# A change to a kernel

A Trainium2 kernel in raw Bass. Each change is traced through the code before it is run; then its result is given, and at the end why.

## The kernel

This version passes the check below.

~~~python
import concourse.bass as bass
from concourse import mybir
from contextlib import ExitStack
P = 128
def rectangles(n):
    room = -(-n * (n - 1) // 2 // P) * P
    for rows in range(n, 0, -1):
        found, j1, at = [], n, 0
        while j1 > 1:
            for r in range(min(rows, j1 - 1), 0, -1):
                rest = (j1 - r) * (j1 - r - 1) // 2
                left, step = j1 - r - 1, max(r - 1, 1)
                least = (left // step) * step * (step - 1) // 2
                if at + r * (j1 - 1) + rest + least <= room:
                    break
            found.append((j1 - r, j1, at))
            at += r * (j1 - 1)
            j1 -= r
        if at <= room:
            return found, room
    raise ValueError(n)
def dlrm_tower(nc, cold_ids, hot_ids, dense, cold, hot, w_dense, w_pairs, b1, w2, b2, w3, out):
    fp32, fp32r, int32 = mybir.dt.float32, mybir.dt.float32r, mybir.dt.int32
    ACT, ALU = mybir.ActivationFunctionType, mybir.AluOpType
    D, B = dense.shape
    HOT = len(hot)
    NC = 1 + len(cold)
    N = NC + HOT
    H1, H2 = w2.shape[1] * P, w2.shape[2]
    M1 = H1 // P
    SIDES = 2
    SB = SIDES * P
    STEPS = B // SB
    RECTANGLES, PLACES = rectangles(N)
    C = PLACES // P
    S = 32
    Q = 4
    GROUPS = [range(q, min(q + Q, len(cold))) for q in range(0, len(cold), Q)]
    NG = len(GROUPS)
    CH = [t.shape[0] // P for t in hot]
    assert all(t.shape[0] % P == 0 for t in hot)
    LOTS, h = [], 0
    while h < HOT:
        n = 2 if h + 1 < HOT and CH[h + 1] == CH[h] else 1
        LOTS.append(range(h, h + n))
        h += n
    NL = len(LOTS)
    PIECES = []
    for lot, tables in enumerate(LOTS):
        ch = CH[tables[0]]
        for chunks in (range(0, ch // 2), range(ch // 2, ch)) if len(tables) > 1 else (range(ch),):
            PIECES.append((lot, chunks))
    NP = len(PIECES)
    LAST_PIECE = [max(n for n, (of, _) in enumerate(PIECES) if of == lot) for lot in range(NL)]
    RING = 3
    PIECE = max(len(chunks) * len(LOTS[lot]) for lot, chunks in PIECES) * SB
    NT = 3
    VISITS = [("hot", 0, 0), ("cold", 0, 0), ("hot", 0, 1), ("cold", 0, 1), ("hot", 0, 2), ("cold", 0, 2),
              ("hot", 0, 3), ("cold", 0, 3), ("cold", 0, 4), ("cold", 1, 0), ("hot", 0, 4), ("cold", 1, 1),
              ("cold", 1, 2), ("cold", 1, 3), ("cold", 1, 4)]
    assert len(VISITS) == SIDES * NG + NL
    BANK = [n % NT for n in range(len(VISITS))]
    PER_STEP = [BANK.count(k) for k in range(NT)]
    COLD_PER_STEP = [sum(BANK[n] == k for n, v in enumerate(VISITS) if v[0] == "cold") for k in range(NT)]
    def visits(i):
        return VISITS
    def visit(i, what, side, q):
        n = visits(i).index((what, side, q))
        k = BANK[n]
        return k, i * PER_STEP[k] + BANK[:n].count(k)
    def cold_filled(i, side, q):
        order = visits(i)
        n = order.index(("cold", side, q))
        k = BANK[n]
        return k, i * COLD_PER_STEP[k] + sum(BANK[m] == k for m in range(n + 1) if order[m][0] == "cold")
    ctx = ExitStack()
    with ctx:
        def sb(name, shape, dt=fp32):
            return ctx.enter_context(nc.sbuf_tensor(name, shape, dt))
        def pb(name, shape):
            return ctx.enter_context(nc.psum_tensor(name, shape, fp32))
        def sem(name):
            return ctx.enter_context(nc.semaphore(name))
        idx = sb("idx", [P, STEPS * SIDES, NC - 1], int32)
        rows = [sb(f"rows{s}", [P, NC - 1, D]) for s in range(SIDES)]
        dense_in = sb("dense_in", [P, SB])
        featT = [sb(f"featT{s}", [P, P * N + S]) for s in range(SIDES)]
        pairs = [sb(f"pairs{s}", [P, PLACES]) for s in range(SIDES)]
        denseT = sb("denseT", [P, SB])
        ident = sb("ident", [P, P])
        sizes = sorted(set(CH))
        row_no_int = sb("row_no_int", [P, sum(sizes)], int32)
        ids_wide = sb("ids_wide", [P, HOT, SB], int32)
        onehot = [sb(f"onehot{o}", [P, PIECE], fp32r) for o in range(RING)]
        table = [[sb(f"table{h}_{x}", [P, CH[h], D], fp32r) for x in ("high", "low")] for h in range(HOT)]
        wd = sb("wd", [P, H1])
        wp = sb("wp", [P, C, H1])
        w2s = sb("w2s", [P, M1, H2])
        w3s = sb("w3s", [P, H2])
        b1s = sb("b1s", [P, M1])
        b2s = sb("b2s", [P, H2])
        y_col = sb("y_col", [P, STEPS, SIDES])
        RAW_PLACES = 5
        RAW = max(max(CH) * D, H1)
        sizes_of = {"hid1": M1 * SB, "weighed": SIDES * H2, "pairsT": C * SB, "square": (N - 1) * S}
        arena = sb("arena", [P, max(RAW_PLACES * RAW, sum(sizes_of.values()))])
        raw = [arena[:, k * RAW:(k + 1) * RAW] for k in range(RAW_PLACES)]
        view, at = {}, 0
        for name, size in sizes_of.items():
            view[name] = arena[:, at:at + size]
            at += size
        hid1 = view["hid1"].rearrange("p (m b) -> p m b", b=SB)
        weighed = view["weighed"].rearrange("p (s h) -> p s h", h=H2)
        pairsT = view["pairsT"].rearrange("p (c b) -> p c b", b=SB)
        square = view["square"].rearrange("p (j i) -> p j i", i=S)
        bankT = [pb(f"bankT{k}", [P, 512]) for k in range(NT)]
        gram = pb("gram", [P, S, S])
        bankH = [pb(f"bankH{k}", [P, 512]) for k in range(2)]
        row_no_bank = pb("row_no", [P, sum(sizes), 1])
        row_no = row_no_bank[:, :, :]
        idx_loaded = sem("idx_loaded")
        ids_loaded = [sem(f"ids_loaded{lot}") for lot in range(NL)]
        dense_loaded = sem("dense_loaded")
        rows_loaded = [[sem(f"rows_loaded{s}_{q}") for q in range(NG)] for s in range(SIDES)]
        small_loaded = sem("small_loaded")
        raw_loaded = [sem(f"raw_loaded{k}") for k in range(RAW_PLACES)]
        high_ready = sem("high_ready")
        split_ready = sem("split_ready")
        wd_ready = sem("wd_ready")
        ident_zero = sem("ident_zero")
        ident_ready = sem("ident_ready")
        row_no_counted = sem("row_no_counted")
        row_no_ready = sem("row_no_ready")
        slack_ready = sem("slack_ready")
        bankT_full = [sem(f"bankT_full{k}") for k in range(NT)]
        bankT_free = [sem(f"bankT_free{k}") for k in range(NT)]
        onehot_ready = sem("onehot_ready")
        onehot_used = sem("onehot_used")
        denseT_ready = sem("denseT_ready")
        gram_full = sem("gram_full")
        square_ready = sem("square_ready")
        pairs_ready = sem("pairs_ready")
        pairsT_full = sem("pairsT_full")
        pairsT_ready = sem("pairsT_ready")
        hid1_full = sem("hid1_full")
        hid1_ready = sem("hid1_ready")
        hid2_full = sem("hid2_full")
        last_hid1_full = sem("last_hid1_full")
        last_hid1_ready = sem("last_hid1_ready")
        last_hid2_full = sem("last_hid2_full")
        biased = sem("biased")
        y_ready = sem("y_ready")
        y_stored = [sem(f"y_stored{k}") for k in range(2)]
        SMALL = 6
        block = ctx.enter_context(nc.Block())
        def by_sample(side):
            return featT[side][:, 0:P * N].rearrange("p (b n) -> p b n", n=N)
        def row_no_of(h, chunks):
            k = sum(size for size in sizes if size < CH[h])
            return row_no[:, k + chunks[0]:k + chunks[-1] + 1, :]
        def hidden1_at(m):
            return bankH[m // 2][:, (m % 2) * SB:(m % 2 + 1) * SB]
        def last_hidden1_at(side, m):
            if side == 0:
                return bankH[m % 2][:, m // 2 * P:(m // 2 + 1) * P]
            g = m % 2 * (S // 2) + m // 2 * (P // S)
            return gram[:, g:g + P // S, :].rearrange("p g j -> p (g j)")
        def hidden2_at(side):
            return bankH[0][:, side * H2:(side + 1) * H2]
        def wait(eng, semaphore, value):
            if not isinstance(value, int) or value > 0:
                eng.wait_ge(semaphore, value)
        @block.sync
        def _(sp):
            def load_raw(n):
                k = n % RAW_PLACES
                wait(sp, split_ready, n - RAW_PLACES + 1)
                sp.dma_start(raw[k][:, 0:CH[n] * D], hot[n].rearrange("(p c) d -> p (c d)", p=P))\
                  .then_inc(raw_loaded[k], 16)
            def load_dense(i):
                wait(sp, denseT_ready, i)
                sp.dma_start(dense_in[:, :], dense[:, i * SB:(i + 1) * SB]).then_inc(dense_loaded, 16)
            def load_ids(i, lot):
                wait(sp, onehot_ready, (i - 1) * NP + LAST_PIECE[lot] + 1 if i else 0)
                h0, h1 = LOTS[lot][0], LOTS[lot][-1] + 1
                sp.dma_start(ids_wide[:, h0:h1, :].rearrange("p h b -> p (h b)"),
                             hot_ids[i:i + 1, h0 * SB:h1 * SB].partition_broadcast(P)).then_inc(ids_loaded[lot], 16)
            def store(i):
                sp.wait_ge(y_ready, i + 2)
                sp.dma_start(out[i, :, :], y_col[:, i, :])\
                  .then_inc(y_stored[i % 2], 16)
            sp.dma_start(idx[:, :, :].rearrange("p t f -> p (t f)"), cold_ids).then_inc(idx_loaded, 16)
            load_ids(0, 0)
            load_raw(0)
            load_raw(1)
            load_ids(0, 1)
            load_raw(2)
            load_raw(3)
            load_dense(0)
            load_raw(4)
            for lot in range(2, NL):
                load_ids(0, lot)
            for n in range(RAW_PLACES, HOT):
                load_raw(n)
            sp.dma_start(wd[:, :], w_dense[:, 0, :]).then_inc(small_loaded, 16)
            wait(sp, split_ready, HOT - RAW_PLACES + 1)
            sp.dma_start(raw[HOT % RAW_PLACES][:, 0:H1], w_dense[:, 1, :]).then_inc(raw_loaded[HOT % RAW_PLACES], 16)
            for dst, src in ((wp[:, :, :], w_pairs), (w2s[:, :, :], w2), (w3s[:, :], w3), (b1s[:, :], b1), (b2s[:, :], b2)):
                sp.dma_start(dst, src).then_inc(small_loaded, 16)
            for i in range(1, STEPS):
                for lot in range(NL):
                    load_ids(i, lot)
                load_dense(i)
                if i > 1:
                    store(i - 2)
            store(STEPS - 2)
            store(STEPS - 1)
            for k in range(2):
                sp.wait_ge(y_stored[k], STEPS // 2 * 16)
        @block.gpsimd
        def _(pool):
            nc.gpsimd.memset(ident[:, :], 0.0).then_inc(ident_zero, 1)
            at = 0
            for size in sizes:
                nc.gpsimd.iota(row_no_int[:, at:at + size], [[1, size]], base=0, channel_multiplier=size)\
                  .then_inc(row_no_counted, 1)
                at += size
            pool.wait_ge(ident_zero, 1)
            nc.gpsimd.affine_select(out=ident[:, :], in_=ident[:, :], compare_op=ALU.not_equal, fill=1.0,
                                    base=0, pattern=[[-1, P]], channel_multiplier=1).then_inc(ident_ready, 1)
            pool.wait_ge(idx_loaded, 16)
            for i in range(STEPS):
                for side in range(SIDES):
                    for q, group in enumerate(GROUPS):
                        if i:
                            k, count = cold_filled(i - 1, side, q)
                            pool.wait_ge(bankT_full[k], count)
                        for slot in group:
                            nc.gpsimd.indirect_dma_start(
                                rows[side][:, slot, :], None, cold[slot][:, :],
                                bass.IndirectOffsetOnAxis(ap=idx[:, i * SIDES + side, slot:slot + 1], axis=0),
                            ).then_inc(rows_loaded[side][q], 16)
        @block.tensor
        def _(pe):
            def hot_piece(i, n):
                lot, chunks = PIECES[n]
                k, count = visit(i, "hot", 0, lot)
                begun = n > 0 and PIECES[n - 1][0] == lot
                if not begun:
                    wait(pe, bankT_free[k], count)
                pe.wait_ge(onehot_ready, i * NP + (n + 1))
                for t, h in enumerate(LOTS[lot]):
                    if isinstance(i, int) and i == 0:
                        pe.wait_ge(split_ready, h + 1)
                    o = bankT[k][:, t * SB:(t + 1) * SB]
                    for m, c in enumerate(chunks):
                        at = (m * len(LOTS[lot]) + t) * SB
                        for x in range(2):
                            last = nc.tensor.matmul(o, table[h][x][:, c, :], onehot[n % RING][:, at:at + SB],
                                                    start=not begun, stop=c == CH[h] - 1 and x == 1,
                                                    skip_group_check=True)
                            begun = True
                last.then_inc(onehot_used, 1)
            def hot_lot(i, lot):
                for n in range(NP):
                    if PIECES[n][0] == lot:
                        hot_piece(i, n)
            def transpose_group(i, side, q):
                k, before = visit(i, "cold", side, q)
                pe.wait_ge(rows_loaded[side][q], i * (16 * len(GROUPS[q])) + 16 * len(GROUPS[q]))
                wait(pe, bankT_free[k], before)
                for n, slot in enumerate(GROUPS[q]):
                    last = nc.tensor.transpose(bankT[k][:, n * P:(n + 1) * P], rows[side][:, slot, :], ident[:, :])
                last.then_inc(bankT_full[k], 1)
            def products(i, side, half):
                if half == 0:
                    upto = visits(i).index(("hot", 0, NL - 1) if side == 0 else ("cold", 1, NG - 1))
                    for k in range(NT):
                        pe.wait_ge(bankT_free[k], i * PER_STEP[k] + BANK[:upto + 1].count(k))
                    wait(pe, square_ready, i * SIDES + side)
                x = featT[side]
                for g in range(half * S // 2, (half + 1) * S // 2):
                    for a in range(P // S):
                        at = (a * S + g) * N
                        last = nc.tensor.matmul(gram[a * S:(a + 1) * S, g, 0:N - 1], x[:, at:at + S],
                                                x[:, at + 1:at + N], start=True, stop=True)
                if half == 1:
                    last.then_inc(gram_full, 1)
            def transpose_pairs(i, side):
                pe.wait_ge(pairs_ready, i * SIDES + (side + 1))
                if side == 0:
                    pe.wait_ge(y_ready, i + 1)
                for c in range(C):
                    last = nc.tensor.transpose(bankH[side][:, c * P:(c + 1) * P], pairs[side][:, c * P:(c + 1) * P],
                                               ident[:, :])
                last.then_inc(pairsT_full, 1)
            def layer1(i, m):
                if m == 0:
                    pe.wait_ge(pairsT_ready, i * SIDES + SIDES)
                    pe.wait_ge(denseT_ready, i + 1)
                o, w = hidden1_at(m), slice(m * P, (m + 1) * P)
                nc.tensor.matmul(o, wd[:, w], denseT[:, :], start=True, stop=False)
                for c in range(C):
                    last = nc.tensor.matmul(o, wp[:, c, w], pairsT[:, c, :], start=False, stop=c == C - 1)
                if m % 2:
                    last.then_inc(hid1_full, 1)
            def layer2(i, side, terms):
                for c in terms:
                    if side == 0 and c % 2 == 0:
                        pe.wait_ge(hid1_ready, i * 2 + (c // 2 + 1))
                    last = nc.tensor.matmul(hidden2_at(side), hid1[:, c, side * P:(side + 1) * P], w2s[:, c, :],
                                            start=c == 0, stop=c == M1 - 1)
                if M1 - 1 in terms:
                    last.then_inc(hid2_full, 1)
            def last_pairs(i, side):
                pe.wait_ge(bankT_free[side], (i + 1) * PER_STEP[side])
                pe.wait_ge(pairs_ready, i * SIDES + (side + 1))
                for c in range(C):
                    last = nc.tensor.transpose(bankT[side][:, c * P:(c + 1) * P],
                                               pairs[side][:, c * P:(c + 1) * P], ident[:, :])
                last.then_inc(pairsT_full, 1)
            def last_layer1(i, side):
                if side == 0:
                    pe.wait_ge(denseT_ready, i + 1)
                    pe.wait_ge(y_ready, i + 1)
                pe.wait_ge(pairsT_ready, i * SIDES + (side + 1))
                b = slice(side * P, (side + 1) * P)
                for m in range(M1):
                    if m > 1:
                        pe.wait_ge(last_hid1_ready, side * M1 + (m - 1))
                    o, w = last_hidden1_at(side, m), slice(m * P, (m + 1) * P)
                    nc.tensor.matmul(o, wd[:, w], denseT[:, b], start=True, stop=False)
                    for c in range(C):
                        last = nc.tensor.matmul(o, wp[:, c, w], pairsT[:, c, b], start=False, stop=c == C - 1)
                    last.then_inc(last_hid1_full, 1)
            def last_layer2(side):
                for c in range(M1):
                    pe.wait_ge(last_hid1_ready, side * M1 + (c + 1))
                    last = nc.tensor.matmul(bankT[2 - 2 * side][:, 0:H2], hid1[:, c, side * P:(side + 1) * P],
                                            w2s[:, c, :], start=c == 0, stop=c == M1 - 1)
                last.then_inc(last_hid2_full, 1)
            def step(i, first=False):
                b = i - 1
                hot_piece(i, 0)
                if not first:
                    products(b, 1, 0)
                hot_piece(i, 1)
                if not first:
                    products(b, 1, 1)
                transpose_group(i, 0, 0)
                hot_lot(i, 1)
                transpose_group(i, 0, 1)
                hot_lot(i, 2)
                if not first:
                    transpose_pairs(b, 0)
                transpose_group(i, 0, 2)
                if not first:
                    transpose_pairs(b, 1)
                hot_lot(i, 3)
                if not first:
                    layer1(b, 0)
                    layer1(b, 1)
                transpose_group(i, 0, 3)
                if not first:
                    layer1(b, 2)
                    layer1(b, 3)
                transpose_group(i, 0, 4)
                transpose_group(i, 1, 0)
                hot_lot(i, 4)
                transpose_group(i, 1, 1)
                if not first:
                    layer2(b, 0, range(M1 // 2))
                products(i, 0, 0)
                if not first:
                    layer2(b, 0, range(M1 // 2, M1))
                transpose_group(i, 1, 2)
                if not first:
                    layer2(b, 1, range(M1 // 2))
                products(i, 0, 1)
                if not first:
                    layer2(b, 1, range(M1 // 2, M1))
                transpose_group(i, 1, 3)
                transpose_group(i, 1, 4)
            for side in range(SIDES):
                pe.wait_ge(slack_ready, side + 1)
            pe.wait_ge(ident_ready, 1)
            step(0, first=True)
            pe.wait_ge(small_loaded, SMALL * 16)
            pe.wait_ge(wd_ready, 1)
            with pe.Fori(1, STEPS) as i:
                step(i)
            last = STEPS - 1
            last_pairs(last, 0)
            products(last, 1, 0)
            products(last, 1, 1)
            last_layer1(last, 0)
            last_pairs(last, 1)
            last_layer2(0)
            last_layer1(last, 1)
            last_layer2(1)
        @block.scalar
        def _(act):
            def high(n):
                k = n % RAW_PLACES
                act.wait_ge(raw_loaded[k], (n // RAW_PLACES + 1) * 16)
                nc.scalar.copy(table[n][0][:, :, :].rearrange("p c d -> p (c d)"), raw[k][:, 0:CH[n] * D])\
                  .then_inc(high_ready, 1)
            def copy_cold(i, side, q):
                k, count = cold_filled(i, side, q)
                act.wait_ge(bankT_full[k], count)
                group = GROUPS[q]
                nc.scalar.copy(by_sample(side)[:, :, 1 + group[0]:1 + group[-1] + 1].rearrange("p b n -> p n b"),
                               bankT[k][:, 0:len(group) * P].rearrange("p (n b) -> p n b", b=P)).then_inc(bankT_free[k], 1)
            def copy_hot(i, lot):
                k, _ = visit(i, "hot", 0, lot)
                if i and lot == 0:
                    act.wait_ge(gram_full, i * SIDES)
                act.wait_ge(onehot_used, i * NP + LAST_PIECE[lot] + 1)
                group, first = LOTS[lot], NC + LOTS[lot][0]
                src = bankT[k][:, 0:len(group) * SB].rearrange("p (n s b) -> p n s b", s=SIDES, b=P)
                for side in range(SIDES):
                    last = nc.scalar.copy(by_sample(side)[:, :, first:first + len(group)].rearrange("p b n -> p n b"),
                                          src[:, :, side, :])
                last.then_inc(bankT_free[k], 1)
            def place_dense(i):
                act.wait_ge(dense_loaded, i * 16 + 16)
                for side in range(SIDES):
                    nc.scalar.copy(by_sample(side)[:, :, 0], dense_in[:, side * P:(side + 1) * P])
            def copy_dense(i):
                nc.scalar.copy(denseT[:, :], dense_in[:, :]).then_inc(denseT_ready, 1)
            def copy_pairs(i, side):
                act.wait_ge(pairsT_full, i * SIDES + (side + 1))
                bank = bankT[side] if i == STEPS - 1 else bankH[side]
                nc.scalar.copy(pairsT[:, :, side * P:(side + 1) * P],
                               bank[:, 0:C * P].rearrange("p (c b) -> p c b", b=P)).then_inc(pairsT_ready, 1)
            def hidden1(i, half):
                act.wait_ge(hid1_full, i * 2 + (half + 1))
                for m in (2 * half, 2 * half + 1):
                    last = nc.scalar.activation(hid1[:, m, :], hidden1_at(m), ACT.Relu, bias=b1s[:, m:m + 1])
                last.then_inc(hid1_ready, 1)
            def last_hidden1(side):
                for m in range(M1):
                    act.wait_ge(last_hid1_full, side * M1 + (m + 1))
                    nc.scalar.activation(hid1[:, m, side * P:(side + 1) * P], last_hidden1_at(side, m), ACT.Relu,
                                         bias=b1s[:, m:m + 1]).then_inc(last_hid1_ready, 1)
            def step(i):
                b = i - 1
                copy_hot(i, 0)
                copy_cold(i, 0, 0)
                copy_hot(i, 1)
                copy_cold(i, 0, 1)
                copy_hot(i, 2)
                copy_pairs(b, 0)
                copy_cold(i, 0, 2)
                copy_pairs(b, 1)
                copy_hot(i, 3)
                place_dense(i)
                hidden1(b, 0)
                copy_cold(i, 0, 3)
                hidden1(b, 1)
                copy_dense(i)
                copy_cold(i, 0, 4)
                copy_cold(i, 1, 0)
                copy_hot(i, 4)
                copy_cold(i, 1, 1)
                copy_cold(i, 1, 2)
                copy_cold(i, 1, 3)
                copy_cold(i, 1, 4)
            for h in range(5):
                high(h)
            copy_hot(0, 0)
            copy_cold(0, 0, 0)
            place_dense(0)
            high(5)
            copy_hot(0, 1)
            copy_cold(0, 0, 1)
            for h in (6, 7, 8):
                high(h)
            copy_hot(0, 2)
            copy_cold(0, 0, 2)
            copy_hot(0, 3)
            copy_cold(0, 0, 3)
            copy_cold(0, 0, 4)
            copy_cold(0, 1, 0)
            copy_hot(0, 4)
            copy_cold(0, 1, 1)
            copy_cold(0, 1, 2)
            copy_cold(0, 1, 3)
            copy_cold(0, 1, 4)
            copy_dense(0)
            act.wait_ge(small_loaded, SMALL * 16)
            act.wait_ge(split_ready, HOT)
            act.wait_ge(wd_ready, 1)
            for i in range(1, STEPS):
                step(i)
            last = STEPS - 1
            copy_pairs(last, 0)
            last_hidden1(0)
            copy_pairs(last, 1)
            last_hidden1(1)
        @block.vector
        def _(dve):
            def low(n):
                k = n % RAW_PLACES
                dve.wait_ge(high_ready, n + 1)
                nc.vector.tensor_tensor(table[n][1][:, :, :].rearrange("p c d -> p (c d)"), raw[k][:, 0:CH[n] * D],
                                        table[n][0][:, :, :].rearrange("p c d -> p (c d)").bitcast(fp32), ALU.subtract)\
                  .then_inc(split_ready, 1)
            def piece(i, n):
                lot, chunks = PIECES[n]
                dve.wait_ge(ids_loaded[lot], i * 16 + 16)
                same = [m for m in range(n) if m % RING == n % RING]
                if same:
                    dve.wait_ge(onehot_used, i * NP + same[-1] + 1)
                elif i:
                    dve.wait_ge(onehot_used, (i - 1) * NP + max(m for m in range(NP) if m % RING == n % RING) + 1)
                h0, h1 = LOTS[lot][0], LOTS[lot][-1] + 1
                width = (h1 - h0) * SB
                shape = [P, len(chunks), width]
                made = onehot[n % RING][:, 0:len(chunks) * width].rearrange("p (c b) -> p c b", b=width)
                given = ids_wide[:, h0:h1, :].rearrange("p h b -> p (h b)").unsqueeze(1).broadcast_to(shape)
                nc.vector.tensor_tensor(made, given, row_no_of(h0, chunks).broadcast_to(shape), ALU.is_equal)\
                  .then_inc(onehot_ready, 1)
            def triangle(i, side):
                dve.wait_ge(gram_full, i * SIDES + (side + 1))
                wait(dve, pairs_ready, i * SIDES + side)
                nc.vector.transpose(square[:, :, :], gram[:, :, 0:N - 1].rearrange("p g j -> p j g"))\
                  .then_inc(square_ready, 1)
                wait(dve, pairsT_full, (i - 1) * SIDES + (side + 1))
                dve.wait_ge(square_ready, i * SIDES + (side + 1))
                for j0, j1, at in RECTANGLES:
                    width = j1 - 1
                    last = nc.vector.tensor_copy(
                        pairs[side][:, at:at + (j1 - j0) * width].rearrange("p (j i) -> p j i", i=width),
                        square[:, j0 - 1:j1 - 1, 0:width])
                last.then_inc(pairs_ready, 1)
            def results(i):
                dve.wait_ge(hid2_full, i * SIDES + SIDES)
                both = bankH[0][:, :].rearrange("p (s h) -> p s h", h=H2)
                nc.vector.tensor_tensor(both, both, b2s[:, :].unsqueeze(1).broadcast_to([P, SIDES, H2]), ALU.add)\
                  .then_inc(biased, 1)
                dve.wait_ge(biased, i + 1)
                for side in range(SIDES):
                    last = nc.vector.scalar_tensor_tensor(weighed[:, side, :], hidden2_at(side), 0.0, w3s[:, :],
                                                          ALU.max, ALU.mult, accum_out=y_col[:, i, side:side + 1])
                last.then_inc(y_ready, 1)
            def last_results(i, side):
                dve.wait_ge(last_hid2_full, side + 1)
                units = bankT[2 - 2 * side][:, 0:H2]
                nc.vector.tensor_tensor(units, units, b2s[:, :], ALU.add).then_inc(biased, 1)
                dve.wait_ge(biased, i + side + 1)
                last = nc.vector.scalar_tensor_tensor(weighed[:, side, :], units, 0.0, w3s[:, :], ALU.max, ALU.mult,
                                                      accum_out=y_col[:, i, side:side + 1])
                if side == SIDES - 1:
                    last.then_inc(y_ready, 1)
            for side in range(SIDES):
                nc.vector.memset(featT[side][:, P * N:P * N + S], 0.0).then_inc(slack_ready, 1)
            nc.vector.memset(y_col[:, :, :], 0.0).then_inc(y_ready, 1)
            dve.wait_ge(row_no_counted, len(sizes))
            nc.vector.tensor_copy(row_no, row_no_int[:, :].unsqueeze(2)).then_inc(row_no_ready, 1)
            dve.wait_ge(row_no_ready, 1)
            for n in range(RING):
                piece(0, n)
            for h in range(4):
                low(h)
            piece(0, 3)
            low(4)
            low(5)
            piece(0, 4)
            piece(0, 5)
            low(6)
            piece(0, 6)
            low(7)
            low(8)
            piece(0, 7)
            piece(0, 8)
            dve.wait_ge(raw_loaded[HOT % RAW_PLACES], HOT // RAW_PLACES * 16 + 16)
            dve.wait_ge(small_loaded, SMALL * 16)
            nc.vector.tensor_tensor(wd[:, :], wd[:, :], raw[HOT % RAW_PLACES][:, 0:H1], ALU.add).then_inc(wd_ready, 1)
            dve.wait_ge(wd_ready, 1)
            for n in range(RING):
                piece(1, n)
            triangle(0, 0)
            for i in range(1, STEPS):
                piece(i, RING)
                piece(i, RING + 1)
                triangle(i - 1, 1)
                for n in range(RING + 2, NP):
                    piece(i, n)
                if i < STEPS - 1:
                    for n in range(RING):
                        piece(i + 1, n)
                triangle(i, 0)
                results(i - 1)
            triangle(STEPS - 1, 1)
            for side in range(SIDES):
                last_results(STEPS - 1, side)
N_TABLES = 26
N_HOT = 9
def kernel(**inputs):
    import numpy as _np
    import concourse.bacc as _bacc
    from concourse import mybir as _mybir
    from concourse.bass_utils import run_bass_kernel_spmd as _run
    dense, ids = _np.asarray(inputs["r_dense_features"]), _np.asarray(inputs["ids"])
    tables = [_np.asarray(inputs[f"tbl_{f}"]) for f in range(N_TABLES)]
    w1, w2, w3 = (_np.asarray(inputs[n]) for n in ("W_top1", "W_top2", "W_top3"))
    b, d, n, h1, h2 = *dense.shape, N_TABLES + 1, w1.shape[1], w2.shape[1]
    by_size = sorted(range(N_TABLES), key=lambda f: len(tables[f]))
    hot, cold = by_size[:N_HOT], sorted(by_size[N_HOT:])
    filled = {f: _np.pad(tables[f], ((0, -len(tables[f]) % P), (0, 0))) for f in hot}
    feature = [0] + [1 + f for f in cold + hot]
    found, places = rectangles(n)
    w_pairs = _np.zeros((places, h1), w1.dtype)
    row = {}
    for i in range(n):
        for j in range(i + 1, n):
            row[i, j] = d + len(row)
    for j0, j1, at in found:
        for j in range(j0, j1):
            for i in range(j):
                pair = tuple(sorted((feature[i], feature[j])))
                w_pairs[at + (j - j0) * (j1 - 1) + i] = w1[row[pair]]
    w_pairs = w_pairs.reshape(-1, P, h1).transpose(1, 0, 2)
    w_dense = _np.stack([w1[0:d], w1[d + len(row):]], axis=1)
    step = 2 * P
    arrays = {
        "cold_ids": ids[:, cold].reshape(b // P, P, -1).transpose(1, 0, 2).reshape(P, -1),
        "hot_ids": ids[:, hot].reshape(b // step, step, -1).transpose(0, 2, 1).reshape(b // step, -1),
        "dense": dense.T,
        **{f"tbl_{f}": filled.get(f, tables[f]) for f in range(N_TABLES)},
        "w_dense": w_dense, "w_pairs": w_pairs,
        "b1": _np.asarray(inputs["b_top1"]).reshape(-1, P).T,
        "w2": w2.reshape(-1, P, h2).transpose(1, 0, 2),
        "b2": _np.broadcast_to(_np.asarray(inputs["b_top2"]).reshape(1, -1), (P, h2)),
        "w3": _np.broadcast_to(w3.reshape(1, -1), (P, h2)),
    }
    nc = _bacc.Bacc("TRN2", target_bir_lowering=False, num_devices=1)
    given = {k: _np.ascontiguousarray(a) for k, a in arrays.items()}
    ap = {k: nc.dram_tensor(f"in_{k}", a.shape, _mybir.dt.from_np(a.dtype), kind="ExternalInput").ap()
          for k, a in given.items()}
    out = nc.dram_tensor("out_y", (b // step, P, 2), _mybir.dt.float32, kind="ExternalOutput").ap()
    dlrm_tower(nc, ap["cold_ids"], ap["hot_ids"], ap["dense"], [ap[f"tbl_{f}"] for f in cold],
               [ap[f"tbl_{f}"] for f in hot], ap["w_dense"], ap["w_pairs"],
               ap["b1"], ap["w2"], ap["b2"], ap["w3"], out)
    r = _run(nc, [{f"in_{k}": a for k, a in given.items()}], core_ids=[0])
    return _np.asarray(r.results[0]["out_y"]).transpose(0, 2, 1).reshape(b, 1)
~~~

## The check

Each version is built for the chip and then run in the instruction-level simulator with its race detector on. The run must end, and the outputs must be finite and agree with the reference within bounds. A version can fail by a data race, a semaphore race, a deadlock, NaN or inf, wrong values, a read of memory that it has not written, or a refusal by the build. The simulator fills memory that was never written with NaN and refuses most reads of bytes that still belong to an earlier tile.

## Change 1, to the kernel above

~~~diff
--- before.py
+++ after.py
@@ -34,6 +34,8 @@
     RECTANGLES, PLACES = rectangles(N)
     C = PLACES // P
     S = 32
+    PARTS = P // S
+    RAW_PLACES = 4
     Q = 4
     GROUPS = [range(q, min(q + Q, len(cold))) for q in range(0, len(cold), Q)]
     NG = len(GROUPS)
@@ -84,7 +86,7 @@
         idx = sb("idx", [P, STEPS * SIDES, NC - 1], int32)
         rows = [sb(f"rows{s}", [P, NC - 1, D]) for s in range(SIDES)]
         dense_in = sb("dense_in", [P, SB])
-        featT = [sb(f"featT{s}", [P, P * N + S]) for s in range(SIDES)]
+        featT = [sb(f"featT{s}", [P, PARTS // 2, S, 2, S]) for s in range(SIDES)]
         pairs = [sb(f"pairs{s}", [P, PLACES]) for s in range(SIDES)]
         denseT = sb("denseT", [P, SB])
         ident = sb("ident", [P, P])
@@ -100,9 +102,8 @@
         b1s = sb("b1s", [P, M1])
         b2s = sb("b2s", [P, H2])
         y_col = sb("y_col", [P, STEPS, SIDES])
-        RAW_PLACES = 5
         RAW = max(max(CH) * D, H1)
-        sizes_of = {"hid1": M1 * SB, "weighed": SIDES * H2, "pairsT": C * SB, "square": (N - 1) * S}
+        sizes_of = {"hid1": M1 * SB, "weighed": SIDES * H2, "pairsT": C * SB, "square": (N - 1) * S, "taken": S * (N - 1)}
         arena = sb("arena", [P, max(RAW_PLACES * RAW, sum(sizes_of.values()))])
         raw = [arena[:, k * RAW:(k + 1) * RAW] for k in range(RAW_PLACES)]
         view, at = {}, 0
@@ -113,6 +114,7 @@
         weighed = view["weighed"].rearrange("p (s h) -> p s h", h=H2)
         pairsT = view["pairsT"].rearrange("p (c b) -> p c b", b=SB)
         square = view["square"].rearrange("p (j i) -> p j i", i=S)
+        taken = view["taken"].rearrange("p (g j) -> p g j", j=N - 1)
         bankT = [pb(f"bankT{k}", [P, 512]) for k in range(NT)]
         gram = pb("gram", [P, S, S])
         bankH = [pb(f"bankH{k}", [P, 512]) for k in range(2)]
@@ -138,6 +140,7 @@
         onehot_used = sem("onehot_used")
         denseT_ready = sem("denseT_ready")
         gram_full = sem("gram_full")
+        gram_taken = sem("gram_taken")
         square_ready = sem("square_ready")
         pairs_ready = sem("pairs_ready")
         pairsT_full = sem("pairsT_full")
@@ -154,7 +157,9 @@
         SMALL = 6
         block = ctx.enter_context(nc.Block())
         def by_sample(side):
-            return featT[side][:, 0:P * N].rearrange("p (b n) -> p b n", n=N)
+            return featT[side][:, :, :, :, :].rearrange("p t g s n -> p n t s g")
+        def pair_grams():
+            return gram[:, :, :].rearrange("p (g s) j -> p g s j", s=2)
         def row_no_of(h, chunks):
             k = sum(size for size in sizes if size < CH[h])
             return row_no[:, k + chunks[0]:k + chunks[-1] + 1, :]
@@ -277,15 +282,23 @@
                     upto = visits(i).index(("hot", 0, NL - 1) if side == 0 else ("cold", 1, NG - 1))
                     for k in range(NT):
                         pe.wait_ge(bankT_free[k], i * PER_STEP[k] + BANK[:upto + 1].count(k))
-                    wait(pe, square_ready, i * SIDES + side)
+                wait(pe, gram_taken, (i * SIDES + side) * 2 + half)
                 x = featT[side]
                 for g in range(half * S // 2, (half + 1) * S // 2):
-                    for a in range(P // S):
-                        at = (a * S + g) * N
-                        last = nc.tensor.matmul(gram[a * S:(a + 1) * S, g, 0:N - 1], x[:, at:at + S],
-                                                x[:, at + 1:at + N], start=True, stop=True)
-                if half == 1:
-                    last.then_inc(gram_full, 1)
+                    for t in range(PARTS // 2):
+                                last = nc.tensor.matmul(pair_grams()[2 * t * S:2 * (t + 1) * S, g % (S // 2), :, 0:N - 1],
+                                                x[:, t, g, :, :].rearrange("p s n -> p (s n)"), x[:, t, g, :, 1:N],
+                                                start=True, stop=True)
+                last.then_inc(gram_full, 1)
+            def last_products(i):
+                for k in range(NT):
+                    pe.wait_ge(bankT_free[k], (i + 1) * PER_STEP[k])
+                pe.wait_ge(gram_taken, (i * SIDES + 1) * 2)
+                for g in range(S):
+                    for a in range(PARTS):
+                        last = nc.tensor.matmul(gram[a * S:(a + 1) * S, g, 0:N - 1], featT[1][:, a // 2, g, a % 2, :],
+                                                featT[1][:, a // 2, g, a % 2, 1:N], start=True, stop=True)
+                last.then_inc(gram_full, 1)
             def transpose_pairs(i, side):
                 pe.wait_ge(pairs_ready, i * SIDES + (side + 1))
                 if side == 0:
@@ -391,8 +404,7 @@
                 step(i)
             last = STEPS - 1
             last_pairs(last, 0)
-            products(last, 1, 0)
-            products(last, 1, 1)
+            last_products(last)
             last_layer1(last, 0)
             last_pairs(last, 1)
             last_layer2(0)
@@ -409,25 +421,40 @@
                 k, count = cold_filled(i, side, q)
                 act.wait_ge(bankT_full[k], count)
                 group = GROUPS[q]
-                nc.scalar.copy(by_sample(side)[:, :, 1 + group[0]:1 + group[-1] + 1].rearrange("p b n -> p n b"),
-                               bankT[k][:, 0:len(group) * P].rearrange("p (n b) -> p n b", b=P)).then_inc(bankT_free[k], 1)
+                nc.scalar.copy(by_sample(side)[:, 1 + group[0]:1 + group[-1] + 1],
+                               bankT[k][:, 0:len(group) * P].rearrange("p (n t s g) -> p n t s g", t=PARTS // 2, s=2, g=S))\
+                  .then_inc(bankT_free[k], 1)
             def copy_hot(i, lot):
                 k, _ = visit(i, "hot", 0, lot)
                 if i and lot == 0:
-                    act.wait_ge(gram_full, i * SIDES)
+                    act.wait_ge(gram_full, i * SIDES * 2)
                 act.wait_ge(onehot_used, i * NP + LAST_PIECE[lot] + 1)
                 group, first = LOTS[lot], NC + LOTS[lot][0]
-                src = bankT[k][:, 0:len(group) * SB].rearrange("p (n s b) -> p n s b", s=SIDES, b=P)
+                src = bankT[k][:, 0:len(group) * SB].rearrange("p (n b) -> p n b", b=SB)
                 for side in range(SIDES):
-                    last = nc.scalar.copy(by_sample(side)[:, :, first:first + len(group)].rearrange("p b n -> p n b"),
-                                          src[:, :, side, :])
+                    last = nc.scalar.copy(by_sample(side)[:, first:first + len(group)],
+                                          src[:, :, side * P:(side + 1) * P]
+                                          .rearrange("p n (t s g) -> p n t s g", t=PARTS // 2, s=2, g=S))
                 last.then_inc(bankT_free[k], 1)
             def place_dense(i):
                 act.wait_ge(dense_loaded, i * 16 + 16)
                 for side in range(SIDES):
-                    nc.scalar.copy(by_sample(side)[:, :, 0], dense_in[:, side * P:(side + 1) * P])
+                    nc.scalar.copy(by_sample(side)[:, 0], dense_in[:, side * P:(side + 1) * P]
+                                   .rearrange("p (t s g) -> p t s g", t=PARTS // 2, s=2, g=S))
             def copy_dense(i):
                 nc.scalar.copy(denseT[:, :], dense_in[:, :]).then_inc(denseT_ready, 1)
+            def take_grams(i, side, half):
+                n = (i * SIDES + side) * 2 + half
+                act.wait_ge(gram_full, n + 1)
+                if half == 0:
+                    wait(act, square_ready, i * SIDES + side)
+                if n == 0:
+                    act.wait_ge(split_ready, HOT)
+                for a in range(PARTS):
+                    mine = slice(a * S, (a + 1) * S)
+                    last = nc.scalar.copy(taken[mine, half * S // 2:(half + 1) * S // 2, :],
+                                          pair_grams()[mine, :, a % 2, 0:N - 1])
+                last.then_inc(gram_taken, 1)
             def copy_pairs(i, side):
                 act.wait_ge(pairsT_full, i * SIDES + (side + 1))
                 bank = bankT[side] if i == STEPS - 1 else bankH[side]
@@ -445,6 +472,8 @@
                                          bias=b1s[:, m:m + 1]).then_inc(last_hid1_ready, 1)
             def step(i):
                 b = i - 1
+                take_grams(b, 1, 0)
+                take_grams(b, 1, 1)
                 copy_hot(i, 0)
                 copy_cold(i, 0, 0)
                 copy_hot(i, 1)
@@ -463,7 +492,9 @@
                 copy_cold(i, 1, 0)
                 copy_hot(i, 4)
                 copy_cold(i, 1, 1)
+                take_grams(i, 0, 0)
                 copy_cold(i, 1, 2)
+                take_grams(i, 0, 1)
                 copy_cold(i, 1, 3)
                 copy_cold(i, 1, 4)
             for h in range(5):
@@ -484,7 +515,9 @@
             copy_cold(0, 1, 0)
             copy_hot(0, 4)
             copy_cold(0, 1, 1)
+            take_grams(0, 0, 0)
             copy_cold(0, 1, 2)
+            take_grams(0, 0, 1)
             copy_cold(0, 1, 3)
             copy_cold(0, 1, 4)
             copy_dense(0)
@@ -522,10 +555,14 @@
                 nc.vector.tensor_tensor(made, given, row_no_of(h0, chunks).broadcast_to(shape), ALU.is_equal)\
                   .then_inc(onehot_ready, 1)
             def triangle(i, side):
-                dve.wait_ge(gram_full, i * SIDES + (side + 1))
+                n = (i * SIDES + side) * 2
+                if n < 4 * STEPS - 2:
+                    dve.wait_ge(gram_taken, n + 2)
+                else:
+                    dve.wait_ge(gram_full, n + 1)
                 wait(dve, pairs_ready, i * SIDES + side)
-                nc.vector.transpose(square[:, :, :], gram[:, :, 0:N - 1].rearrange("p g j -> p j g"))\
-                  .then_inc(square_ready, 1)
+                mine = taken[:, :, :] if n < 4 * STEPS - 2 else gram[:, :, 0:N - 1]
+                nc.vector.transpose(square[:, :, :], mine.rearrange("p g j -> p j g")).then_inc(square_ready, 1)
                 wait(dve, pairsT_full, (i - 1) * SIDES + (side + 1))
                 dve.wait_ge(square_ready, i * SIDES + (side + 1))
                 for j0, j1, at in RECTANGLES:
@@ -554,7 +591,7 @@
                 if side == SIDES - 1:
                     last.then_inc(y_ready, 1)
             for side in range(SIDES):
-                nc.vector.memset(featT[side][:, P * N:P * N + S], 0.0).then_inc(slack_ready, 1)
+                nc.vector.memset(featT[side][:, :, :, :, N:S].rearrange("p t g s n -> p (t g s) n"), 0.0).then_inc(slack_ready, 1)
             nc.vector.memset(y_col[:, :, :], 0.0).then_inc(y_ready, 1)
             dve.wait_ge(row_no_counted, len(sizes))
             nc.vector.tensor_copy(row_no, row_no_int[:, :].unsqueeze(2)).then_inc(row_no_ready, 1)
~~~

### Trace

1. The diff, hunk by hunk.
- `PARTS = 4`; `RAW_PLACES` becomes 4 (was 5).
- `featT` becomes `[P, 2, 32, 2, 32]`, each sample padded from 27 to 32 features.
- The arena gains a view `taken` of 32*26 floats.
- New semaphore `gram_taken`.
- `by_sample` is now a view `p n t s g`; new view `pair_grams()`, `[P,16,2,32]`.
- `products` does 64-column matmuls, increments `gram_full` per half, and waits on `gram_taken` instead of `square_ready`.
- `last_products` replaces the two final calls.
- Act copies are re-shaped; the `copy_hot` wait becomes `gram_full` 4i; new `take_grams`, with six call sites.
- `triangle` reads `taken`, or `gram` on the last trip; the slack memset changes shape.

2. Constants. N=27, NC=18, HOT=9, 17 cold tables, NG=5. The assert on `VISITS` gives NL=5, so NP=9. The `bankH` uses give M1=4, H1=512, H2=256. PLACES=384, C=3. Table sizes are not printed, so `RAW = max(max(CH) * D, H1)` is known only as at least 512.

3. Four raw places: does the load order still close? `load_raw(4)` now waits `split_ready` 1. Sync has by then issued ids for lots 0 and 1 and raw 0 to 3. DVE makes pieces 0 to 2 (lots 0 and 1), then low(0), after Act's high(0). Act's high(4) waits `raw_loaded[0]` 32, which raw 0 and raw 4 supply. Ids for lots 2 to 4 follow on sync. `load_raw(8)` waits 5; low(4) needs only high(4) and piece(0,3), which needs `onehot_used` 1. PE's piece 0 needs `split_ready` 2. No cycle.

4. The second dense weight goes to `raw[9 % 4]`, place 1, after `split_ready` 6, so low(5) is done. `raw_loaded[1]` sees tables 1 and 5, then this load: 48. DVE waits `HOT // RAW_PLACES * 16 + 16` = 48. Equal.

5. Does `taken` meet raw bytes still live? Offsets: hid1 0, weighed 1024, pairsT 1536, square 2304, taken 3136 to 3968. The arena is at least 3968. Act's first write follows `act.wait_ge(split_ready, HOT)`, after every table read from the arena. The w_dense load into `[RAW, RAW+512)` is not covered, because `wd_ready` is waited for only later on Act. Overlap needs RAW between 2625 and 3967, meaning a largest CH from 21 to 30. At CH=8, for instance, the w_dense load in place 1 covers 1024 to 1536, clear of `taken`. The printed lines do not decide the size; the explicit HOT wait suits a place 1 that lies lower. This remains a conditional risk.

6. Layout. A sample b of a side is t*64+s*32+g, so a=2t+s and b=a*32+g, the old numbering. The matmul gives 64 rows by [2, 26]. Row block s with column block s is the wanted Gram. `take_grams` reads partitions a*32 onward, `:, a % 2, 0:N - 1`, into `taken` rows half*16 to half*16+15. PE wrote `g % (S // 2)`, so row g lands at g. `triangle` then transposes `p g j -> p j g` in the same shape [P,26,32] as before. Values agree.

7. Operand legality. Outputs start at partition 0 or 64 with 64 partitions, one bank each: pair rows 0 to 7 are floats 0 to 511, and 8 to 15 the second bank. `start=True` clears bits over that bank and its quadrants, harmless since nothing accumulates. The stationary operand is 64 contiguous floats. Act outputs such as `by_sample(side)[:, 1 + ...]` have four free dims (n,t,s,g); the Trainium skill describes an engine operand as a start address with a 4-D step/count layout, apart from the channel count. Four fit. `take_grams` starts at multiples of 32 partitions. The memset dims t,g,s have strides 2048, 64, 32 and merge.

8. Are the padding columns written? The memset covers `N:S` and PE waits `slack_ready` 2 before the first step. Features 0 to 26 come from `place_dense`, the cold copies and the hot copies; half 0 of `products` waits `bankT_free` on all three banks through the last needed visit. `place_dense` precedes those later incrementing copies on Act's strict FIFO, as before.

9. Gram hand-over. With n=(2i+side)*2+half, `products` waits `gram_taken` n and `take_grams` waits `gram_full` n+1. Trip one: PE fills half 0 (full 1), Act takes (taken 1), PE fills half 1 over the same rows after taken 1, Act takes (2), DVE waits 2. A middle trip i=3 side 1: n=14, fill after taken 14, half 1 after 15, `triangle` waits 16. The removed `square_ready` wait guarded DVE's read of `gram`, which is now a read of `taken`; Act's half 0 waits `square_ready` i*2+side, the number of transposes already finished. Ordered.

10. Last trip: `last_products` waits taken 4*STEPS-2, which Act's final `take_grams(i, 0, 1)` reaches. `gram_full` ends at 4(STEPS-1)+2+1 = 4*STEPS-1; `triangle` waits n+1 = 4*STEPS-1. All 32 rows and 26 columns are written. The later reuse of `gram` in `last_layer1(last, 1)` follows `pairs_ready`, hence the transpose.

11. Deadlock by queues. Act step(i) starts with the takes of (b,1); PE has `hot_piece(i,0)`, products half 0, `hot_piece(i,1)`, products half 1. Half 1 needs take half 0, which needs `square_ready` 2b+1. DVE ran `triangle(b,0)` in the previous trip. `piece(i,4)` on DVE waits `onehot_used` for piece 1, which follows products half 0, which needs only older takes. `triangle(b,1)` next waits both takes, with no dependence back on DVE. In the second part Act takes (i,0,0) before copying cold (1,2); PE issues that transpose after products half 0 and before half 1. Matching.

12. featT reuse: `copy_hot(i,0)` waits `gram_full` 4i, every half of step i-1, before anything else in the step overwrites featT. Closed.

13. Space: featT grows 4864 bytes. The arena goes from max(5 RAW, 3136) to max(4 RAW, 3968) floats, so RAW=1024 returns 4096 bytes. The total cannot be formed without the table sizes.

14. Weighing: no certain fault was found. The riskiest access is Act's first write of `taken`, closed against table data by `act.wait_ge(split_ready, HOT)`, and against the dense weight only by its place in the arena. Second is the four-dim Act output. The forecast is a pass.

Verdict before the run: it passes the check (chance of passing: 77 in 100).

### Result

The version failed with a data race.

~~~text
RaceCondition: Single-core race (core 0)
WRITE(arena) without proper synchronization with prior op WRITE(arena) that updates raw_loaded0 to 32, but this WRITE only waited on raw_loaded0 >= 16. Both are SDMA packets (numbered per (queue, engine) ring, over the whole run, in the order their producers registered them): prior is packets on HWDGE queue of SP (qSPDynamicHW) engines 0,1,2,3,4,5,6,7,8,9,10,11,12,13,14,15 (#8 on engine 0); current is packets on HWDGE queue of SP (qSPDynamicHW) engines 0,1,2,3,4,5,6,7,8,9,10,11,12,13,14,15 (#12 on engine 0): same ring (engine 0), but no packet from #8 up to (not including) #12 carries DMB or W [cut]
Prior Instruction I-61 :  SP DMACopy wait:S[split_ready]>=1 out=[dt.float32@arena_set:[[5120, 128], [1, 1024]]] in=[dt.float32@in_tbl_20_set:[[1024, 128], [1, 1024]]] queue=qSPDynamicHW mode=Copy oob_is_err=True cce_op=AluOpType.bypass single_packet=False ant_dge_precooked=True  update:S[raw_loaded0]+=16
Current Instruction I-66 :  SP DMACopy wait:S[split_ready]>=1 out=[dt.float32@arena_set:[[5120, 128], [1, 1024]]] in=[dt.float32@in_tbl_20_set:[[1024, 128], [1, 1024]]] queue=qSPDynamicHW mode=Copy oob_is_err=True cce_op=AluOpType.bypass single_packet=False ant_dge_precooked=True  update:S[raw_loaded0]+=16
~~~

## Trying a fix

Both instructions in the message are SP loads of `in_tbl_20` into the first 1024 floats of the 5120-float arena, and both wait for `split_ready` 1. With `RAW_PLACES = 4` that wait belongs only to `load_raw(4)`: 4 - 4 + 1. The prologue issues `load_raw(4)` explicitly, then `for n in range(RAW_PLACES, HOT)` starts at 4 and issues it again; with five places it started at 5. The prior load raises `raw_loaded0` to 32, while the current one is ordered only after 16, so two writes of the same bytes are unordered. The duplicate would also give `high(8)` its 48 before table 8 lands. The message is cut after `DMB or W`. A repair must load table 4 once. Starting the loop at 5 keeps the explicit early load; the literals in Act's `high` calls still fit.

~~~diff
--- before.py
+++ after.py
@@ -206,5 +206,5 @@
             for lot in range(2, NL):
                 load_ids(0, lot)
-            for n in range(RAW_PLACES, HOT):
+            for n in range(5, HOT):
                 load_raw(n)
             sp.dma_start(wd[:, :], w_dense[:, 0, :]).then_inc(small_loaded, 16)
~~~

Place 0 now receives tables 0, 4 and 8, giving 16, 32 and 48, each later load ordered behind the `low` that frees the place. Place 1 still reaches 48. The arena pitch implies RAW 1280, so the dense weight occupies 1280 to 1792, clear of `taken` at 3136. The space total is unchanged. The remaining risk is a fault in the new gram hand-over or the four-dimensional copies that this early race hid; their counts agree on recounting, so passing is likely. Chance of passing: 87 in 100.

The patched version passed the check.

The pass confirms that the second load of table 4 was the fault, and that nothing it hid fails the check; the patched version was not run on a chip. Starting the loop at 5 cures it, adds no wait and gives up nothing of the change. Deleting the explicit `load_raw(4)` and keeping `range(RAW_PLACES, HOT)` would be another place to mend; no run tested that.

## Why change 1 failed

The deciding rule is in the Trainium skill's page "DMA: Bandwidth & Descriptors": transfers on one queue are not ordered in their writes, and a wait for the full completion count of the earlier one before the later is issued orders them. Before the change, the loop began just after the explicit calls, so each table was loaded once, and each of tables 5 to 8 behind the `low` that freed its place.

A chip could be harmed as well (not run). The two equal writes alone store the same bytes, but the extra 16 could let `high(8)` pass before table 8 has landed, and the duplicate is not ordered against load 8 either.

The trace in hindsight. Step 3 went wrong. It wrote "`load_raw(4)` now waits `split_ready` 1" and then took up `load_raw(8)`, assuming that the loop that issues it still began after the explicit calls. `range(RAW_PLACES, HOT)` was never expanded against them. Summing `raw_loaded[0]` would also have shown it: increments for 0, 4, 4 and 8 reach 64, while the last wait, in `high(8)`, is for 48. Step 4 made that kind of sum for place 1 only, where 48 is right.

Step 14's "no certain fault" falls with this. The risk left open in step 5 is settled by the arena row in the message: 5120 floats are 4 times 1280, so the second dense weight occupies 1280 to 1792, clear of `taken` at 3136 to 3968. The patched version keeps that layout.

To carry over. When a change alters a ring-size constant, expand every loop whose range uses it next to the hand-written calls before it, and total each slot's semaphore increments against every wait on it.
